# A change to a kernel

A Trainium2 kernel in Tile. Each change is traced through the code before it is run; then its result is given, and at the end why.

## The inputs

From the reference program:

~~~python
kernel_name = 'mk_seq_postln_d1_jaxref_r4_eec7fc'
_drawn_inputs = setup_inputs
def setup_inputs(seed: int=0):
    np.random.seed(seed)
    _w = jnp.asarray
    def _L0_attn_setup():
        import jax, jax.numpy as jnp
        import numpy as np
        B, T, C = (2, 512, 256)
        N_HEAD = 16
        HEAD_DIM = C // N_HEAD
        ATTN_MODE = 'local'
        LOCAL_ATTN_CTX = 64
        def build_mask(n, attn_mode, local_attn_ctx):
            i = jnp.arange(n)[:, None]
            j = jnp.arange(n)[None, :]
            causal = j <= i
            if attn_mode == 'all':
                return causal
            if attn_mode == 'local':
                return causal & (j >= i - local_attn_ctx)
            if attn_mode == 'strided':
                return causal & (j % local_attn_ctx == 0)
            raise ValueError(attn_mode)
        key = jax.random.key(seed)
        k1, k2, k3 = jax.random.split(key, 3)
        s = 0.02
        return {'x': jax.random.normal(k1, (B, T, C), dtype=jnp.float32), 'W_attn': jax.random.normal(k2, (C, 3 * C), dtype=jnp.float32) * s, 'b_attn': jnp.zeros((3 * C,), dtype=jnp.float32), 'W_proj': jax.random.normal(k3, (C, C), dtype=jnp.float32) * s, 'b_proj': jnp.zeros((C,), dtype=jnp.float32)}
    _L0_attn_in = _L0_attn_setup()
    def _L0_ffn_setup():
        import jax, jax.numpy as jnp
        import numpy as np
        LN_EPS = 1e-12
        key = jax.random.key(seed)
        ks = jax.random.split(key, 8)
        B, S, H, I, E = (4, 512, 256, 1024, 8)
        sH = 1.0 / np.sqrt(H)
        sI = 1.0 / np.sqrt(I)
        return {'hidden_states': jax.random.normal(ks[0], (B, S, H), dtype=jnp.float32), 'Wr': jax.random.uniform(ks[1], (E, H), jnp.float32, -sH, sH), 'W1': jax.random.uniform(ks[2], (E, H, I), jnp.float32, -sH, sH), 'b1': jax.random.uniform(ks[3], (E, I), jnp.float32, -sH, sH), 'Wo': jax.random.uniform(ks[4], (I, H), jnp.float32, -sI, sI), 'bo': jax.random.uniform(ks[5], (H,), jnp.float32, -sI, sI), 'gamma': jnp.ones((H,), jnp.float32), 'beta': jnp.zeros((H,), jnp.float32)}
    _L0_ffn_in = _L0_ffn_setup()
    _d = {'L0_attn_x': _L0_attn_in['x'], 'L0_attn_W_attn': _L0_attn_in['W_attn'], 'L0_attn_b_attn': _L0_attn_in['b_attn'], 'L0_attn_W_proj': _L0_attn_in['W_proj'], 'L0_attn_b_proj': _L0_attn_in['b_proj'], 'L0_ffn_Wr': _L0_ffn_in['Wr'], 'L0_ffn_W1': _L0_ffn_in['W1'], 'L0_ffn_b1': _L0_ffn_in['b1'], 'L0_ffn_Wo': _L0_ffn_in['Wo'], 'L0_ffn_bo': _L0_ffn_in['bo'], 'L0_ffn_gamma': _L0_ffn_in['gamma'], 'L0_ffn_beta': _L0_ffn_in['beta']}
    _x0 = _d['L0_attn_x']
    _d['L0_attn_x'] = jax.random.normal(jax.random.fold_in(jax.random.key(seed), 1), (2, 2048, 256), dtype=_x0.dtype)
    del _x0
    return _d
def setup_inputs(seed=0):
    import zlib
    import numpy as np
    out = dict(_drawn_inputs(seed))
    spreads = {'L0_attn_b_attn': (0.0, 0.1),
     'L0_attn_b_proj': (0.0, 0.1),
     'L0_ffn_gamma': (1.0, 0.2),
     'L0_ffn_beta': (0.0, 0.1)}
    factors = {'L0_attn_W_attn': 3.177, 'L0_ffn_b1': 8.0, 'L0_ffn_bo': 5.907}
    for name, (base, spread) in spreads.items():
        noise = np.random.default_rng([zlib.crc32(name.encode()), seed]).standard_normal(out[name].shape)
        drawn = base * np.exp(spread * noise) if base else spread * noise
        out[name] = jnp.asarray(drawn.astype(out[name].dtype))
    for name, factor in factors.items():
        out[name] = (out[name] * factor).astype(out[name].dtype)
    return out
~~~

## The kernel

This version passes the check below. Parts that the changes do not touch are left out, as marked.

~~~python
from contextlib import ExitStack
from functools import partial
import concourse.bass as bass
import concourse.tile as tile
from concourse import mybir
from concourse.bass import ds, ts
from concourse.masks import make_identity
from concourse._compat import with_exitstack
F32 = mybir.dt.float32
BF16 = mybir.dt.bfloat16
I32 = mybir.dt.int32
AF = mybir.ActivationFunctionType
ALU = mybir.AluOpType
AX = mybir.AxisListType
P = 128
CTX = 64
HD = 16
CH = 512
TPC = CH // P
NEG = -1.0e30
GAP = 64
SPLIT = (0, 8, 16, 28, 32)
PIECES = 8
WARM = 16
EARLY = 2
# ... lines 26 to 28 left out
def kernel_body(
    ctx: ExitStack,
# ... lines 31 to 44 left out
):
    nc = tc.nc
    B, T, C = x.shape
    E, _, FF = w1.shape
    KC = C // P
    NH = C // HD
    NT = B * T // P
    TPB = T // P
    NF = FF // P
    NB = (B * T - E) // P + E
    GB = 3
    NA = SPLIT[EARLY] - E + 1
    NFULL = -((E * (P - 1) - B * T) // P)
    ND = NT - NFULL
    NPB = NB - NFULL
    assert C == 256 and NH == 16 and NPB > ND + GB
    xf = x.rearrange("b t c -> (b t) c")
    of = out.rearrange("b t c -> (b t) c")
    const = ctx.enter_context(tc.tile_pool(name="const", bufs=1))
    wpool = ctx.enter_context(tc.tile_pool(name="wpool", bufs=1))
    dram = ctx.enter_context(tc.tile_pool(name="dram", bufs=1, space=bass.MemoryType.DRAM))
    x1_d = dram.tile([B * T, C], F32, name="x1_d")
# ... lines 67 to 77 left out
    fw = ctx.enter_context(tc.tile_pool(name="fw", bufs=1))
    b1_rows = fw.tile([E * NF, P], F32, name="b1_rows")
    b1T = fw.tile([P, E, NF], F32, name="b1T")
    wo_sb = fw.tile([P, NF, C], F32, name="wo_sb")
    bo_bc = fw.tile([P, C], F32, name="bo_bc")
    ga_bc = fw.tile([P, C], F32, name="ga_bc")
    be_bc = fw.tile([P, C], F32, name="be_bc")
    eids, g_idx, s_idx = [], [], []
    for n, name in ((NA, "a"), (NFULL - NA, "b"), (NPB, "c")):
        eids.append(fw.tile([P, n], I32, name=f"eid_{name}"))
    for n, name in ((NA, "a"), (NFULL - NA, "b"), (ND, "c")):
        g_idx.append(fw.tile([P, n], I32, name=f"g_idx_{name}"))
    s_idx = g_idx[0:2] + [fw.tile([P, ND], I32, name="s_idx_c")]
    nblocks = fw.tile([P, 1], I32, name="nblocks")
    begins = fw.tile([P, NPB], I32, name="begins")
    ps_s = ctx.enter_context(tc.tile_pool(name="ps_s", bufs=1, space=bass.MemoryType.PSUM))
    ps_t = ctx.enter_context(tc.tile_pool(name="ps_t", bufs=2, space=bass.MemoryType.PSUM))
    ps_m = ctx.enter_context(tc.tile_pool(name="ps_m", bufs=2, space=bass.MemoryType.PSUM))
    def psum(name):
# ... lines 97 to 103 stand in the diff
    xgs, wbs, bcs, xTs, gTs, phs, pys = {}, {}, {}, {}, {}, {}, {}
    xbos, xbes, experts, picked = {}, {}, {}, {}
    banks_of = {}
    def of_block(tables, b, rows=slice(None)):
        n = 0 if b < NA else 1 if b < NFULL else 2
        at = b - (0, NA, NFULL)[n]
        return tables[n][rows, at : at + 1]
    def gather(b):
        if b < NFULL:
            xg = f6.tile([P, C], F32, tag="xg", name=f"xg_{b}")
        else:
            xg = late["d"].tile([P, C], F32, tag="xd", name=f"xd_{b}")
        nc.gpsimd.indirect_dma_start(
            out=xg,
            out_offset=None,
            in_=x1_d[0 : (SPLIT[EARLY] * P if b < NA else B * T), :],
# ... lines 120 to 122 left out
    def load_weights(b, part=None):
        if part in (None, 0):
# ... lines 125 to 132 left out
        if part is None:
# ... lines 134 to 138 left out
    def residuals(b):
        pool, n = (late["s"], "") if b < NFULL else (late["d"], "d")
        xbos[b] = pool.tile([P, C], F32, tag=f"xbo{n}", name=f"xbo_{b}")
        nc.gpsimd.tensor_tensor(xbos[b], xgs[b], bo_bc, ALU.add)
        xbes[b] = xgs[b] if n else pool.tile([P, C], F32, tag="xbe", name=f"xbe_{b}")
        nc.gpsimd.tensor_tensor(xbes[b], xgs[b], be_bc, ALU.add)
    def turn_in(b):
# ... lines 146 to 149 left out
        if b < NFULL:
            xT = f3.tile([P, KC, P], F32, tag="xgT", name=f"xgT_{b}")
        else:
            xT = late["xT"][:, :, ts(b - NFULL, P)]
        xTs[b] = px, xT
    def keep_in(b):
        px, xT = xTs[b]
        nc.scalar.copy(xT, px[:, 0:C].rearrange("p (k t) -> p k t", k=KC))
    def pick(b):
        at = nc.scalar.value_load(
            begins[0:1, b - NFULL : b - NFULL + 1], min_val=0, max_val=ND * P
        )
        xT = late["x"].tile([P, KC, P], F32, tag="xpT", name=f"xpT_{b}")
        nc.scalar.copy(xT, late["xT"][:, :, ds(at, P)])
        picked[b] = at, xT
    def first_layer(b, units):
        wb, xT = wbs[b], (picked[b][1] if b in picked else xTs[b][1])
        for f in units:
            h = f // (NF // 2)
            if f == 0:
                if b < NFULL:
                    gTs[b] = f2.tile([P, NF, P], F32, tag="gT", name=f"gT_{b}")
                banks_of[b] = 2 * (len(banks_of) % 2)
            if f % (NF // 2) == 0:
                phs[b, h] = ps_s.tile(
                    [P, 4, P], F32, tag=f"s{banks_of[b] + h}", name=f"ph_{b}_{h}"
                )
            for k in range(KC):
                nc.tensor.matmul(
                    phs[b, h][:, f % (NF // 2), :],
                    lhsT=wb[:, k, ts(f, P)], rhs=xT[:, k, :],
                    start=(k == 0), stop=(k == KC - 1),
                )
    def gelus(b, h):
        ph = phs.pop((b, h))
# ... lines 185 to 190 left out
    def second_layer(b):
        gT = gTs.pop(b) if b < NFULL else late["gT"][:, :, ts(b - NFULL, P)]
        py = psum(f"py2_{b}")
        for f in range(NF):
            nc.tensor.matmul(
                py[:, 0:C], lhsT=gT[:, f, :], rhs=wo_sb[:, f, :],
# ... lines 197 to 208 left out
    def finish_block(b, places=s_idx):
        y = late["3"].tile([P, C], F32, tag="y", name=f"y_{b}")
        nc.vector.tensor_tensor(y, pys.pop(b)[:, 0:C], xbos[b], ALU.add)
# ... lines 212 to 219 left out
        res = late["3"].tile([P, C], F32, tag="res", name=f"res_{b}")
        nc.vector.tensor_scalar(res, y, mv[:, 0:1], rs, ALU.subtract, ALU.mult)
        nc.gpsimd.indirect_dma_start(
            out=of[:, :],
            out_offset=bass.IndirectOffsetOnAxis(ap=of_block(places, b), axis=0),
            in_=res,
            in_offset=None,
            bounds_check=B * T - 1,
# ... lines 228 to 230 left out
    with ExitStack() as att:
        aw = att.enter_context(tc.tile_pool(name="aw", bufs=1))
        xp = att.enter_context(tc.tile_pool(name="xp", bufs=2))
        p2 = att.enter_context(tc.tile_pool(name="p2", bufs=2))
        small = att.enter_context(tc.tile_pool(name="small", bufs=4))
        def load_x(c):
            xt = xp.tile([P, TPC, C], F32, tag="xt", name=f"xt_{c}")
            nc.sync.dma_start(
                out=xt, in_=xf[ts(c, CH), :].rearrange("(j p) c -> p j c", p=P)
            )
            return xt
        xts = {0: load_x(0)}
        bst = aw.tile([3 * KC, P], F32, name="bst")
        nc.sync.dma_start(out=bst, in_=b_attn.rearrange("(g p) -> g p", p=P))
        wa = aw.tile([P, KC, 3 * C], F32, name="wa")
        wav = w_attn.rearrange("(k p) f -> p k f", p=P)
        for n in range(3):
            nc.sync.dma_start(out=wa[:, :, ts(n, C)], in_=wav[:, :, ts(n, C)])
        bv_bc = aw.tile([P, C], F32, name="bv_bc")
        nc.sync.dma_start(out=bv_bc, in_=b_attn[2 * C : 3 * C].partition_broadcast(P))
        wrs = aw.tile([E, C], F32, name="wrs")
        nc.sync.dma_start(out=wrs, in_=wr)
        wpj = aw.tile([P, KC, C], F32, name="wpj")
        bp_bc = aw.tile([P, C], F32, name="bp_bc")
# ... lines 255 to 264 left out
        def turn_router():
            pw = psum("pw")
# ... lines 267 to 271 left out
        par_i = aw.tile([P, 1], I32, name="par_i")
        nc.gpsimd.iota(par_i, pattern=[[0, 1]], base=0, channel_multiplier=1)
        nc.vector.tensor_scalar(par_i, par_i, HD, None, ALU.bitwise_and)
        par_f = aw.tile([P, 1], F32, name="par_f")
        nc.vector.tensor_copy(par_f, par_i)
        half = aw.tile([P, 2], F32, name="half")
        unit = HD**-0.5 / HD
        nc.vector.tensor_scalar(half[:, 0:1], par_f, -unit, HD**-0.5, ALU.mult, ALU.add)
        nc.vector.tensor_scalar(half[:, 1:2], par_f, unit, None, ALU.mult)
# ... lines 281 to 288 stand in the diff
            nc.gpsimd.iota(lag_i[part], pattern=[[0, 2], [1, CTX]], base=0, channel_multiplier=-1)
        nc.vector.tensor_copy(row63[:, 0:1], row_i)
        nc.vector.tensor_scalar(row63[:, 0:1], row63[:, 0:1], CTX - 1.0, None, ALU.is_equal)
        nc.vector.tensor_scalar(row63[:, 1:2], row63[:, 0:1], -1.0, 1.0, ALU.mult, ALU.add)
        temps = p2.tile([P, 4, 4, P], F32, tag="pT", name="temps", bufs=1)
        off, lag, one, two = (temps[:, n, 0, :] for n in range(4))
        far = temps[:, 0, 1, :]
        nc.vector.tensor_copy(off, off_i)
        nc.vector.tensor_copy(lag, lag_i.rearrange("p a q -> p (a q)"))
        nc.vector.tensor_scalar(lag, lag, 0.0, row63[:, 0:1], ALU.is_gt, ALU.max)
        m_a = aw.tile([P, P], BF16, name="m_a")
        nc.vector.tensor_scalar(m_a, lag, NEG, None, ALU.mult)
        nc.vector.tensor_scalar(one, off, 0.0, row63[:, 1:2], ALU.is_equal, ALU.mult)
        nc.vector.tensor_scalar(two, off, CTX + 1.0, None, ALU.is_equal)
        nc.vector.tensor_tensor(one, one, two, ALU.subtract)
        nc.vector.tensor_scalar(two, off, 1.5, row63[:, 0:1], ALU.is_gt, ALU.mult)
        nc.vector.tensor_tensor(one, one, two, ALU.add)
        m_b = aw.tile([P, 4, P], BF16, name="m_b")
        nc.vector.tensor_copy(m_b, one.unsqueeze(1).to_broadcast([P, 4, P]))
        m_b = m_b.rearrange("p h c -> p (h c)")
        nc.vector.tensor_scalar(far, off, float(CTX), NEG, ALU.is_gt, ALU.mult)
        nc.vector.tensor_scalar(off, off, 0.0, NEG, ALU.is_lt, ALU.mult)
        nc.vector.tensor_tensor(off, off, far, ALU.add)
        nc.vector.memset(off[low, 0:CTX], NEG)
        m_first = aw.tile([P, 4, P], BF16, name="m_first")
        nc.vector.tensor_copy(m_first, off.unsqueeze(1).to_broadcast([P, 4, P]))
        m_first = m_first.rearrange("p h c -> p (h c)")
        pw = psum("warm")
        for n in range(WARM):
            nc.tensor.transpose(pw[:, 0:P], ident, ident)
        bqkv = aw.tile([P, 3 * KC], F32, name="bqkv")
        pb = psum("pb")
        nc.tensor.transpose(pb[:, 0 : 3 * KC], bst, ident[0 : 3 * KC, 0 : 3 * KC])
        nc.vector.tensor_copy(bqkv, pb[:, 0 : 3 * KC])
        bq1 = aw.tile([P, KC], F32, name="bq1")
# ... lines 324 to 343 stand in the diff
                            lhsT=axT[c][:, k, ts(2 * part + a, P)],
# ... lines 345 to 358 stand in the diff
                ks[c] = p2.tile([P, KC, CTX + CH], F32, tag="k", name=f"k_{c}")
                if first:
                    nc.gpsimd.memset(ks[c][:, :, 0:CTX], 0.0)
                else:
                    nc.gpsimd.tensor_copy(ks[c][:, :, 0:CTX], ks[c - 1][:, :, CH : CH + CTX])
            else:
                vs[c] = p2.tile([P, TPC, NH // 2, 3, HD], F32, tag="v", name=f"v_{c}")
                nc.gpsimd.memset(vs[c][:, :, :, 1, :].rearrange("p j m d -> p (j m) d"), 0.0)
                vh[c] = p2.tile([P, TPC, NH // 2, 3, HD], F32, tag="h", name=f"h_{c}")
                if first:
                    nc.gpsimd.memset(vh[c][0:CTX, 0].rearrange("p m s d -> p (m s d)"), 0.0)
        def keep(c, piece, part):
            pm = pxs.pop((c, piece, part))
            if piece == 0:
                if part == 0:
                    nc.scalar.copy(axT[c][:, part, :], pm)
                else:
                    nc.vector.tensor_copy(axT[c][:, part, :], pm)
            elif piece == 1:
                bias = bqkv[:, part : part + 1]
                if part == 0:
                    nc.scalar.activation(
                        qs[c][:, part, 1, :], pm, AF.Identity,
                        bias=bq1[:, part : part + 1], scale=half[:, 1:2],
                    )
                else:
                    nc.vector.tensor_scalar(
                        qs[c][:, part, 1, :], pm, bias, half[:, 1:2], ALU.add, ALU.mult
                    )
                nc.vector.tensor_scalar(
                    qs[c][:, part, 0, :], pm, bias, half[:, 0:1], ALU.add, ALU.mult
                )
            elif piece == 2:
                f = KC + part
                if part == 0:
                    nc.scalar.activation(
                        ks[c][:, part, CTX : CTX + CH], pm, AF.Identity,
                        bias=bqkv[:, f : f + 1], scale=1.0,
                    )
                else:
                    nc.vector.tensor_scalar(
                        ks[c][:, part, CTX : CTX + CH], pm, bqkv[:, f : f + 1], None, ALU.add
                    )
            else:
                for a in range(2):
                    nc.vector.tensor_tensor(
                        vs[c][:, 2 * part + a, :, 0::2, :],
                        pm[:, ts(a, C)].rearrange("p (m s d) -> p m s d", s=2, d=HD),
# ... lines 407 to 411 left out
                if part == 0 and c % (TPB // TPC) > 0:
                    nc.sync.dma_start(
                        out=h[low, 0].rearrange("p m s d -> p (m s d)"),
                        in_=vs[c - 1][high, TPC - 1].rearrange("p m s d -> p (m s d)"),
                    )
                t0, t1 = 2 * part, 2 * part + 2
                t2 = min(t1 + 1, TPC)
# ... lines 419 to 425 left out
        def scores(i):
            c, j = divmod(i, TPC)
            banks[i] = {}
            for r in range(4):
                sc = ps_s.tile([P, 4, P], F32, tag=f"s{r}", name=f"s_{i}_{r}")
# ... lines 431 to 438 left out
            for g in range(KC):
                for o in range(2):
                    for r in range(4):
                        rows = slice(32 * r, 32 * r + 32)
                        for a in range(2):
                            t0 = j * P + a * CTX
                            nc.tensor.matmul(
                                banks[i][r][a * CTX : (a + 1) * CTX, 2 * g + o, :],
                                lhsT=qs[c][rows, g, o, t0 : t0 + CTX],
# ... lines 448 to 451 left out
        def row_max(i, r):
            if r == 0:
                probs[i] = p2.tile([P, 4, 4, P], F32, tag="pr", name=f"pr_{i}", bufs=3)
                maxes[i] = small.tile([P, 4, 4], F32, tag="nm", name=f"nm_{i}")
            nc.vector.tensor_reduce(maxes[i][:, r, :], banks[i][r], AX.X, ALU.max, negate=True)
# ... lines 457 to 462 left out
        def fold(i, pair):
            pr = probs[i]
            if pair == 0:
                sums[i] = p2.tile([P, NH, P // 2], F32, tag="fd", name=f"fd_{i}")
            fd = sums[i]
            two = slice(2 * pair, 2 * pair + 2)
            nc.gpsimd.tensor_tensor(
                fd[:, 8 * pair : 8 * pair + 8, :],
                pr[:, two, :, 0:CTX].rearrange("p r x c -> p (r x) c"),
                pr[:, two, :, CTX:P].rearrange("p r x c -> p (r x) c"), ALU.add,
            )
            if pair == 1:
                n = P // 4
                while n >= 8:
                    nc.gpsimd.tensor_tensor(
                        fd[:, :, 0:n], fd[:, :, 0:n], fd[:, :, n : 2 * n], ALU.add
                    )
                    n //= 2
# ... lines 481 to 490 stand in the diff
                ri.rearrange("p (r g o) -> p r g o", r=4, g=KC).unsqueeze(4).to_broadcast(
                    [P, 4, KC, 2, HD]
                ),
            )
            rTs[i] = rw
        def turn(i, r):
            if r == 0:
                pTs[i] = p2.tile([P, 4, 4, P], F32, tag="pT", name=f"pT_{i}", bufs=1)
            pt = ps_t.tile([P, 4, P], F32, tag="pt", name=f"pt_{i}_{r}")
# ... lines 500 to 502 left out
        def keep_turned(i, r):
            pt = pts.pop((i, r))
# ... lines 505 to 508 left out
        def weigh(i):
            c, j = divmod(i, TPC)
            pT = pTs.pop(i)
            pa = psum(f"pa_{i}")
            values = [t[c][:, j].rearrange("p m s d -> p m (s d)") for t in (vh, vs)]
            for g in range(KC):
                for a in range(2):
                    for o in range(2):
                        for r in range(4):
                            nc.tensor.matmul(
                                pa[32 * r : 32 * r + 32, g * P + a * CTX : g * P + (a + 1) * CTX],
                                lhsT=values[a][:, 4 * g + r, o * HD : o * HD + 32],
                                rhs=pT[:, r, 2 * g + o, a * CTX : (a + 1) * CTX],
# ... lines 522 to 524 left out
        def keep_weighed(i):
            av = p2.tile([P, KC, P], F32, tag="av", name=f"av_{i}", bufs=3)
            nc.scalar.copy(av.rearrange("p g t -> p (g t)"), pas.pop(i)[:, 0:C])
            avs[i] = av
        def turn_inverse(i):
            pt = ps_t.tile([P, 4, P], F32, tag="pt", name=f"pr1_{i}")
            rw = rTs.pop(i).rearrange("p g r o d -> p g (r o d)")
            for g in range(KC):
                nc.tensor.transpose(pt[:, g, :], rw[:, g, :], ident)
            rTs[i] = pt
        def normalise(i):
            nc.vector.tensor_tensor(avs[i], avs[i], rTs.pop(i)[:, 0:KC, :], ALU.mult)
        def join(i):
            c, j = divmod(i, TPC)
            av = avs.pop(i)
            py = ps_t.tile([P, 4, P], F32, tag="pt", name=f"py_{i}")
            py = py.rearrange("p a b -> p (a b)")
            for k in range(KC):
                nc.tensor.matmul(
                    py[:, 0:C], lhsT=av[:, k, :], rhs=wpj[:, k, :],
                    start=(k == 0), stop=(k == KC - 1),
                )
            s = xbs[c][:, j, :]
            nc.vector.tensor_tensor(s, py[:, 0:C], s, ALU.add)
# ... lines 549 to 552 left out
            norms[i] = mv
        def norm_scale(i):
            mv = norms[i]
            rs = small.tile([P, 1], F32, tag="rs", name=f"rs_{i}")
            nc.gpsimd.tensor_tensor(rs, mv[:, 1:2], eps_block, ALU.add)
            nc.gpsimd.tensor_tensor(rs, rs, minus_half, ALU.pow)
            norms[i] = mv, rs
# ... lines 560 to 566 stand in the diff
            nc.sync.dma_start(out=x1_d[ts(i, P), :], in_=x1)
            x1s[i] = x1
        def turn_x1(i):
            c, j = divmod(i, TPC)
            if j == 0:
                x1Ts[c] = p2.tile([P, TPC, KC, P], F32, tag="x1T", name=f"x1T_{c}", bufs=1)
            pt = ps_t.tile([P, 4, P], F32, tag="pt", name=f"px1_{i}")
            x1 = x1s.pop(i)
            for k in range(KC):
                nc.tensor.transpose(pt[:, k, :], x1[:, ts(k, P)], ident)
            pts[i] = pt
        def keep_x1(i):
            c, j = divmod(i, TPC)
            nc.scalar.copy(x1Ts[c][:, j], pts.pop(i)[:, 0:KC, :])
        def route(c):
            pl = ps_t.tile([P, 4, P], F32, tag="pt", name=f"pl_{c}")
            for k in range(KC):
                for j in range(TPC):
                    nc.tensor.matmul(
# ... lines 586 to 592 stand in the diff
            pl = ps_t.tile([P, 4, P], F32, tag="pt", name=f"pl1_{c}")
            nc.tensor.transpose(pl[:, 0, :], x1Ts.pop(c), ident)
            nc.vector.tensor_copy(
                logits[:, ts(c, TPC), :],
                pl[:, 0, :].rearrange("p (j e) -> p j e", e=32)[:, :, 0:E],
            )
        logits = rt.tile([P, NT, E], F32, name="logits")
        hots, ranks, carry, pads = {}, {}, {}, {}
        lows = rt.tile([P, NT], F32, name="lows")
        highs = rt.tile([P, NT], I32, name="highs")
# ... lines 603 to 609 stand in the diff
            return ti, tf
        def routing_constants():
            e_rank = iota([P, E], [[-1, E]], E, 0, "e_rank")[1]
            e_gap = iota([P, E], [[GAP, E]], 0, 0, "e_gap")[1]
            col = iota([P, P], [[1, P]], 0, 0, "col")
            own = iota([P, 1], [[0, 1]], 0, 1, "own")[1]
            tile1 = iota([P, NT], [[1, NT]], 1, 0, "tile1")[1]
            before = rt.tile([P, P], BF16, name="before")
# ... lines 618 to 622 left out
            ones = rt.tile([P, P], BF16, name="ones")
            nc.gpsimd.memset(ones, 1.0)
            one_e = rt.tile([P, E], F32, name="one_e")
            nc.gpsimd.memset(one_e, 1.0)
            none = rt.tile([P, E], F32, name="none")
            nc.gpsimd.memset(none, 0.0)
            carry[-1] = none
            for n, (t0, t1) in enumerate(lots):
                pads[n] = rt.tile([P, t1 - t0 + 1, E], BF16, name=f"oh_{n}")
                nc.gpsimd.memset(pads[n][:, t1 - t0, :], 0.0)
            return e_rank, col, own, before, ones, one_e, tile1, e_gap
        def hot(n):
# ... lines 635 to 637 left out
            top = rt.tile([P, w], F32, name=f"top_{n}")
            nc.vector.tensor_reduce(top, lg, AX.X, ALU.max)
            yield
            eq = rt.tile([P, w, E], F32, name=f"eq_{n}")
# ... lines 642 to 649 left out
            first = rt.tile([P, w], F32, name=f"first_{n}")
            nc.vector.tensor_reduce(first, eq, AX.X, ALU.max)
            yield
            oh = pads[n]
            nc.vector.tensor_tensor(
                oh[:, 0:w, :], eq, first.unsqueeze(2).to_broadcast([P, w, E]), ALU.is_equal
            )
            hots[n] = oh, first
# ... lines 658 to 674 left out
        def places(n):
# ... lines 676 to 678 left out
            pos = rt.tile([P, w + 1, E], F32, name=f"pos_{n}")
            nc.vector.tensor_tensor(
                pos, ranks.pop(n), carry[n - 1].unsqueeze(1).to_broadcast([P, w + 1, E]),
# ... lines 682 to 685 left out
            sel = rt.tile([P, w, E], F32, name=f"sel_{n}")
            nc.vector.tensor_tensor(sel, pos[:, 0:w, :], oh[:, 0:w, :], ALU.mult)
            yield
            r = rt.tile([P, w], F32, name=f"r_{n}")
            nc.vector.tensor_reduce(r, sel, AX.X, ALU.add)
            yield
            spot = rt.tile([P, w], I32, name=f"spot_{n}")
            nc.vector.tensor_copy(spot, r)
            yield
            low = rt.tile([P, w], I32, name=f"low_{n}")
# ... lines 696 to 701 left out
        def one_hots(engine, t):
            col = consts[1][1]
            pool = rt if t < SPLIT[EARLY] else late["r"]
# ... lines 705 to 707 left out
        def late_one_hots(engine, t0, t1):
# ... lines 709 to 713 left out
        def listed(n, ends):
            b = (NA, NFULL - NA, NPB)[n]
            col = consts[1][1]
            done = (late["r"] if n else rt).tile([P, b, E], F32, name=f"done_{n}")
# ... lines 718 to 724 left out
            ef = rt.tile([P, b], F32, name=f"ef_{n}")
# ... lines 726 to 731 left out
            label = rt.tile([P, b], F32, name=f"label_{n}")
# ... lines 733 to 737 left out
        def marked(n, label, base):
# ... lines 739 to 741 left out
            at = rt.tile([P, w], F32, name=f"at_{n}")
# ... lines 743 to 758 left out
        def marks_of(n, label, at):
# ... lines 760 to 762 left out
            for t in range(0, w, 16):
                some = slice(t, t + 16)
# ... lines 765 to 780 left out
        def table(n):
# ... lines 782 to 793 left out
            if n == 2:
                nc.vector.tensor_copy(s_idx[2], g_idx[2])
                some = slice(ND - GB, ND)
                nc.vector.tensor_scalar(s_idx[2][:, some], g_idx[2][:, some], beyond, None, ALU.add)
        def counted(n, cnt, more):
            whole = rt.tile([P, E], I32, name=f"whole_{n}")
            nc.vector.tensor_scalar(whole, cnt, more, None, ALU.add)
            yield
            nc.vector.tensor_scalar(whole, whole, 7, None, ALU.logical_shift_right)
            yield
            nblk = rt.tile([P, E], F32, name=f"nblk_{n}")
            nc.vector.tensor_copy(nblk, whole)
            yield
            return nblk
        taken = rt.tile([P, E], F32, name="taken")
        def first_blocks():
            one_e = consts[5]
            full = yield from counted(0, carry[EARLY - 1], 0.0)
            ends = rt.tile([P, E], F32, name="ends_0")
# ... lines 813 to 815 left out
            base = rt.tile([P, E], F32, name="base_0")
# ... lines 817 to 823 left out
        def other_blocks():
# ... lines 825 to 828 left out
            ends = rt.tile([P, E], F32, name="ends_1")
# ... lines 830 to 832 left out
            first = rt.tile([P, E], F32, name="first_of")
            nc.vector.tensor_tensor(first, ends, left, ALU.subtract)
            yield
            base = rt.tile([P, E], F32, name="base_1")
            nc.vector.tensor_tensor(base, first, taken, ALU.subtract)
            yield
            yield from marked(1, label, base)
            nc.vector.tensor_scalar(first, first, -1.0, float(NFULL - NA), ALU.mult, ALU.add)
            yield
            nc.vector.scalar_tensor_tensor(first, first, 0.0, left, ALU.max, ALU.min)
            yield
            nc.vector.tensor_tensor(taken, taken, first, ALU.add)
            yield
        beyond = rt.tile([P, 1], F32, name="beyond")
        def rest_blocks():
            one_e, e_gap, col = consts[5], consts[7], consts[1][1]
            cnt = carry[len(lots) - 1]
            names = ("ends_2", "count", "stop", "begin", "base_2")
            ends, count, stop, begin, base = [rt.tile([P, E], F32, name=k) for k in names]
# ... lines 852 to 856 left out
            nc.vector.tensor_scalar(nblocks, ends[:, E - 1 : E], float(NFULL), None, ALU.add)
            yield
            nc.vector.tensor_scalar(
                beyond, ends[:, E - 1 : E], float(NPB - GB), float(2 * B * T),
# ... lines 861 to 863 left out
            nc.vector.scalar_tensor_tensor(count, taken, -float(P), cnt, ALU.mult, ALU.add)
            yield
            nc.vector.tensor_tensor_scan(stop, one_e, count, 0.0, ALU.mult, ALU.add)
            yield
            nc.vector.tensor_tensor(begin, stop, count, ALU.subtract)
# ... lines 869 to 872 left out
            nc.vector.scalar_tensor_tensor(base, base, -float(P), begin, ALU.mult, ALU.add)
# ... lines 874 to 894 left out
            full, place, rank = [rt.tile([P, NT], F32, name=k) for k in ("full", "place", "rk")]
            yield from of_expert(full, taken, 2)
            yield from of_expert(place, begin, 3)
# ... lines 898 to 905 left out
            spot = rt.tile([P, 2, NT], I32, name="late_spot")
# ... lines 907 to 913 left out
            late_lows.append(full)
# ... lines 915 to 920 left out
            n = E * NF
            nc.tensor.transpose(pb1[:, 0, 0:n], b1_rows, ident[0:n, 0:n])
            nc.vector.tensor_copy(b1T.rearrange("p e f -> p (e f)"), pb1[:, 0, 0:n])
        ET = mybir.EngineType
        order = ctx.enter_context(ExitStack())
        order.enter_context(
# ... lines 927 to 937 stand in the diff
                project(0, n, part)
                keep(0, n, part)
            if n == 0:
                load_rest()
        def quick_sums(i, r):
            if r == 0:
# ... lines 944 to 958 stand in the diff
        def rest(task):
            for _ in running[task]:
                pass
        for n in range(len(lots)):
# ... lines 963 to 995 stand in the diff
            row_max(t, 0)
            if i == 0:
                consts = routing_constants()
                for r in range(1, 4):
                    row_max(t, r)
                for r in range(2):
# ... lines 1002 to 1014 stand in the diff
                    fold(t, pair)
                continue
            if i == 3:
                turn_router()
            if u is not None:
# ... lines 1020 to 1036 stand in the diff
                task()
            if u is not None:
                turn(u, 2)
# ... lines 1040 to 1049 stand in the diff
            if w is not None:
                turn_inverse(w)
                normalise(w)
            if t == NT - 1:
# ... lines 1054 to 1062 stand in the diff
            if t < NT - 1:
                fold(t, 1)
            if u is not None:
                keep_weighed(u)
            if z is not None:
                turn_x1(z)
                keep_x1(z)
            if i == TPC:
                load_experts()
            if i == 2 * TPC:
                turn_biases()
            if i >= TPC + 3 and (i - 3) % TPC == 0:
                turn_logits((i - 3) // TPC - 1)
            for task in plan.get(i, ()):
                task()
            if t == NT - 1:
# ... lines 1079 to 1088 stand in the diff
        lot = len(lots) - 2
        tiles = list(range(*lots[lot]))
        norm_scale(z)
        for n in range(4 * (NT - 27), 3 * PIECES):
            load_weights(n // PIECES, n % PIECES)
        turn_in(0)
        keep_in(0)
# ... lines 1096 to 1109 left out
        norm(z)
        join(w)
        norm_scale(w)
# ... lines 1113 to 1124 left out
        rest(("hot", lot))
        rank(lot)
        norm(w)
        some(("places", lot), 1)
# ... lines 1129 to 1131 left out
        norm_scale(u)
# ... lines 1133 to 1137 left out
        norm(u)
        rest(("places", lot))
# ... lines 1140 to 1142 left out
        route(NT // TPC - 1)
# ... lines 1144 to 1148 left out
        turn_logits(NT // TPC - 1)
        second_layer(0)
    late["s"] = ctx.enter_context(tc.tile_pool(name="fls", bufs=4))
    late["r"] = ctx.enter_context(tc.tile_pool(name="flr", bufs=1))
    late["3"] = ctx.enter_context(tc.tile_pool(name="fl3", bufs=3))
    late["d"] = ctx.enter_context(tc.tile_pool(name="fld", bufs=ND))
    late["x"] = ctx.enter_context(tc.tile_pool(name="flx", bufs=3))
    late["xT"] = late["r"].tile([P, KC, (ND + 1) * P], F32, name="late_xT")
    late["gT"] = late["r"].tile([P, NF, (ND + 1) * P], F32, name="late_gT")
# ... lines 1158 to 1167 stand in the diff
        if at < len(line):
            load_weights(line[at])
    def block(b):
        last = finish_block(b - 1)
        next(last)
        for task in beside.get((b, 0), ()):
            task()
        if b + 3 < NFULL:
            gather(b + 3)
        if b + 1 < NFULL:
# ... lines 1178 to 1180 left out
        next(last)
        next(last)
        next(last)
        for task in beside.get((b, 1), ()):
            task()
        if b + 1 < NFULL:
# ... lines 1187 to 1189 left out
        if b + 2 < NFULL:
            turn_in(b + 2)
            keep_in(b + 2)
        for n in firsts[b]:
            if n >= NFULL:
# ... lines 1195 to 1198 left out
        n = b - begin + 1 + NFULL
        if NFULL <= n < NFULL + ND:
# ... lines 1201 to 1203 left out
        for m in firsts.get(b + 1, ()):
            if m >= NFULL:
                pick(m)
        next(last)
        for task in beside.get((b, 2), ()):
            task()
        if begin - 2 <= b < begin - 2 + ND:
            gather(b - begin + 2 + NFULL)
        second_layer(b)
    lot = len(lots) - 1
    beside = {
        (1, 0): [partial(rest, ("hot", lot))],
        (1, 2): [partial(rank, lot)] + [partial(one_hots, nc.gpsimd, t) for t in tiles[:4:2]],
        (2, 0): [partial(rest, ("places", lot))],
        (2, 1): [partial(one_hots, nc.vector, t) for t in range(*lots[lot], 2)]
        + [partial(some, "others", 3)],
        (2, 2): [partial(one_hots, nc.gpsimd, t) for t in tiles[4:8:2]],
        (3, 0): [partial(some, "others", 6)],
        (3, 1): [partial(some, "others", 9)],
        (3, 2): [partial(one_hots, nc.gpsimd, t) for t in tiles[8::2]],
# ... lines 1224 to 1240 stand in the diff
        )
    beside[8, 2] = [partial(nc.gpsimd.memset, late["xT"][:, :, ND * P :], 0.0)]
    def close(blocks, places):
        last = iter(())
        for b in blocks:
            if b not in pys:
                second_layer(b)
            this = finish_block(b, places)
            next(this)
            next(this)
            next(last, None)
            next(this)
            next(this)
            last = this
        next(last)
# ... lines 1256 to 1258 left out
    for b in range(1, NFULL):
        block(b)
    close(range(NFULL - 1, NT), s_idx)
    order.close()
    needed = nc.values_load(nblocks[0:1, 0:1], min_val=0, max_val=NB)
    with tc.If(needed > main):
        with tc.manual_schedule(engines={ET.PE, ET.DVE, ET.Activation, ET.Pool, ET.SP}):
            for b in range(main, NB):
                load_weights(b)
                pick(b)
            for b in range(main, NB):
# ... lines 1270 to 1272 left out
            close(range(NT - GB, NT), g_idx)
# ... lines 1274 to 1278 left out
def kernel(**inputs):
# ... lines 1280 to 1286 left out
    for name in _INS:
        a = _np.ascontiguousarray(inputs[name])
        arrays[f"in_{name}_dram"] = a
        args.append(nc.dram_tensor(f"in_{name}_dram", a.shape, _mybir.dt.from_np(a.dtype), kind="ExternalInput").ap())
    for i, (shape, dtype) in enumerate(_OUTS):
        dt = _mybir.dt.from_np(_np.dtype(dtype))
        args.append(nc.dram_tensor(f"out_{i}_dram", shape, dt, kind="ExternalOutput").ap())
# ... lines 1294 to 1298 left out
~~~

## The check

Each version is built for the chip and then run in the instruction-level simulator with its race detector on. The run must end, and the outputs must be finite and agree with the reference within bounds. A version can fail by a data race, a semaphore race, a deadlock, NaN or inf, wrong values, a read of memory that it has not written, or a refusal by the build. The simulator fills memory that was never written with NaN and refuses most reads of bytes that still belong to an earlier tile. Tile gives a tile its slot at its first write; tiles of one tag take their slots in the order in which the code first writes them, while other ready work may be reordered; a deadlock over slots is found when the kernel is built.

## Change 1, to the kernel above

~~~diff
--- before.py
+++ after.py
@@ -97,7 +97,7 @@
         return ps_m.tile([P, 512], F32, tag="pm", name=name)
     f2 = ctx.enter_context(tc.tile_pool(name="f2", bufs=2))
     f3 = ctx.enter_context(tc.tile_pool(name="f3", bufs=3))
-    f6 = ctx.enter_context(tc.tile_pool(name="f6", bufs=5))
+    f6 = ctx.enter_context(tc.tile_pool(name="f6", bufs=4))
     fs = ctx.enter_context(tc.tile_pool(name="fs", bufs=4))
     late = {}
     rt = ctx.enter_context(tc.tile_pool(name="rt", bufs=1))
@@ -281,8 +281,9 @@
         low, high = slice(0, CTX), slice(CTX, P)
         row63 = aw.tile([P, 2], F32, name="row63")
         row_i = aw.tile([P, 1], I32, name="row_i")
-        off_i = aw.tile([P, P], I32, name="off_i")
-        lag_i = aw.tile([P, 2, CTX], I32, name="lag_i")
+        tempi = p2.tile([P, 4, 4, P], I32, tag="pr", name="tempi", bufs=3)
+        off_i = tempi[:, 0, 0, :]
+        lag_i = tempi[:, 0, 1, :].rearrange("p (a q) -> p a q", a=2)
         for part in (low, high):
             nc.gpsimd.iota(row_i[part], pattern=[[0, 1]], base=0, channel_multiplier=1)
             nc.gpsimd.iota(off_i[part], pattern=[[1, P]], base=0, channel_multiplier=-1)
@@ -324,20 +325,22 @@
         nc.vector.tensor_scalar(bq1, bqkv[:, 0:KC], half[:, 1:2], None, ALU.mult)
         qs, ks, vs, vh, xbs, axT, x1s, x1Ts, pxs = {}, {}, {}, {}, {}, {}, {}, {}, {}
         pts, banks, probs, maxes, sums, pTs, pas, rTs, avs, norms = [{} for _ in range(10)]
-        def project(c, piece, part):
-            pm = psum(f"pj_{c}_{piece}_{part}")
+        def project(c, piece, part, halves=(0, 1)):
+            if halves[0] == 0:
+                pxs[c, piece, part] = psum(f"pj_{c}_{piece}_{part}")
+            pm = pxs[c, piece, part]
             if piece == 0:
                 for j in range(TPC):
                     nc.tensor.transpose(pm[:, ts(j, P)], xts[c][:, j, ts(part, P)], ident)
             elif piece in (1, 2):
                 f = (piece - 1) * KC + part
-                for k in range(KC):
+                for k in halves:
                     nc.tensor.matmul(
                         pm, lhsT=wa[:, k, ts(f, P)], rhs=axT[c][:, k, :],
                         start=(k == 0), stop=(k == KC - 1),
                     )
             else:
-                for a in range(2):
+                for a in halves:
                     for k in range(KC):
                         nc.tensor.matmul(
                             pm[:, ts(a, C)],
@@ -345,14 +348,10 @@
                             rhs=wa[:, k, 2 * C : 3 * C],
                             start=(k == 0), stop=(k == KC - 1),
                         )
-            pxs[c, piece, part] = pm
         def prepare(c, piece):
             first = c % (TPB // TPC) == 0
             if piece == 0:
-                if c + 1 < B * T // CH:
-                    xts[c + 1] = load_x(c + 1)
-                axT[c] = p2.tile([P, KC, CH], F32, tag="xT", name=f"xT_{c}", bufs=1)
-                xbs[c] = xp.tile([P, TPC, C], F32, tag="xb", name=f"xb_{c}")
+                axT[c] = p2.tile([P, KC, CH], F32, tag="xT", name=f"xT_{c}")
             elif piece == 1:
                 qs[c] = p2.tile([P, KC, 2, CH], F32, tag="q", name=f"q_{c}")
             elif piece == 2:
@@ -481,10 +480,13 @@
         def inverse(i):
             sm = small.tile([P, NH], F32, tag="sm", name=f"sm_{i}")
             nc.vector.tensor_reduce(sm, sums.pop(i)[:, :, 0:8], AX.X, ALU.add)
-            spread_inverse(i, sm)
-        def spread_inverse(i, sm):
+            invert(i, sm)
+        def invert(i, sm):
             ri = small.tile([P, NH], F32, tag="ri", name=f"ri_{i}")
             nc.vector.reciprocal(ri, sm)
+            rTs[i] = ri
+        def spread_inverse(i):
+            ri = rTs.pop(i)
             rw = p2.tile([P, KC, 4, 2, HD], F32, tag="rw", name=f"rw_{i}")
             nc.gpsimd.tensor_copy(
                 rw.rearrange("p g r o d -> p r g o d"),
@@ -560,7 +562,7 @@
         def norm(i):
             c, j = divmod(i, TPC)
             mv, rs = norms.pop(i)
-            x1 = xp.tile([P, C], F32, tag="x1", name=f"x1_{i}", bufs=3)
+            x1 = xp.tile([P, C], F32, tag="x1", name=f"x1_{i}")
             nc.vector.tensor_scalar(
                 x1, xbs[c][:, j, :], mv[:, 0:1], rs, ALU.subtract, ALU.mult
             )
@@ -586,7 +588,7 @@
                         pl[32 * j : 32 * j + 32, 0, :], lhsT=wrT[:, k, :], rhs=x1Ts[c][:, j, k, :],
                         start=(k == 0), stop=(k == KC - 1),
                     )
-            lT = p2.tile([P, P], F32, tag="lT", name=f"lT_{c}")
+            lT = p2.tile([P, P], F32, tag="lT", name=f"lT_{c}", bufs=1)
             nc.scalar.copy(lT, pl[:, 0, :])
             x1Ts[c] = lT
         def turn_logits(c):
@@ -603,7 +605,11 @@
         rows, late_rows, late_lows = {}, {}, []
         lots = list(zip(SPLIT[:-1], SPLIT[1:]))
         def iota(shape, pattern, base, cm, name):
-            ti = rt.tile(shape, I32, name=f"{name}_i")
+            if shape == [P, P]:
+                ti = p2.tile([P, NH, P // 2], I32, tag="fd", name=f"{name}_i")
+                ti = ti.rearrange("p a b -> p (a b)")[:, 0:P]
+            else:
+                ti = rt.tile(shape, I32, name=f"{name}_i")
             nc.gpsimd.iota(ti, pattern=pattern, base=base, channel_multiplier=cm)
             tf = rt.tile(shape, F32, name=name)
             nc.gpsimd.tensor_copy(tf, ti)
@@ -927,11 +933,14 @@
             tc.manual_schedule(engines={ET.PE, ET.DVE, ET.Activation, ET.Pool, ET.SP})
         )
         def add_bias(c, tiles=TPC, first=0):
+            if first == 0:
+                xbs[c] = xp.tile([P, TPC, C], F32, tag="xb", name=f"xb_{c}")
             some = slice(first, first + tiles)
             nc.gpsimd.tensor_tensor(
                 xbs[c][:, some], xts[c][:, some],
                 bp_bc.unsqueeze(1).to_broadcast([P, tiles, C]), ALU.add,
             )
+        xts[1] = load_x(1)
         for n in range(3):
             prepare(0, n)
             for part in range(2):
@@ -944,15 +953,27 @@
                 sums[i] = small.tile([P, NH], F32, tag="sm", name=f"sm_{i}")
             nc.vector.tensor_reduce(sums[i][:, ts(r, 4)], probs[i][:, r], AX.X, ALU.add)
             if r == 3:
-                spread_inverse(i, sums.pop(i))
-        parts = [(c, n, p) for c in range(1, NT // TPC) for n in range(TPC) for p in range(2)]
-        work, at = {0: parts[:4]}, 4
-        for i in range(1, NT - 2):
-            count = 2 if i < NT - TPC - 4 else 1
-            work[i] = parts[at : at + count]
-            at += count
-        assert at == len(parts)
-        plan, spread, running = {}, {}, {}
+                invert(i, sums.pop(i))
+                spread_inverse(i)
+        parts = [(c, n, p) for c in range(1, NT // TPC) for n in range(1, TPC) for p in range(2)]
+        line = iter(parts[2:])
+        def whole():
+            return next(line) + ((0, 1),)
+        work = {i: [None, None] for i in range(NT)}
+        for i in range(1, NT - 1):
+            c = i // TPC + (1 if i % TPC == 0 else 2)
+            if i % 2 == 0 and c < NT // TPC:
+                work[i] = [(c, 0, 0 if i % TPC else 1, (0, 1)), whole()]
+            elif i == 3 or NT - 7 <= i < NT - 3:
+                one = next(line)
+                work[i] = [one + ((0,),), one + ((1,),)]
+            elif i == NT - 3:
+                one = next(line)
+                work[i][1], work[i + 1][1] = one + ((0,),), one + ((1,),)
+            elif i < NT - 3:
+                work[i] = [whole(), whole()]
+        assert next(line, None) is None
+        plan, spread, early, running = {}, {}, {}, {}
         def some(task, count):
             for _ in range(count):
                 next(running[task], None)
@@ -963,33 +984,29 @@
             running["hot", n], running["places", n] = hot(n), places(n)
         running["first"], running["others"] = first_blocks(), other_blocks()
         running["rest"] = rest_blocks()
-        def put(at, *call):
-            plan.setdefault(at, []).append(partial(*call))
+        def put(at, *call, to=plan):
+            to.setdefault(at, []).append(partial(*call))
         for n, (t0, t1) in enumerate(lots[:EARLY]):
             at = t1 + 4
-            put(at, some, ("hot", n), 3)
-            put(at + 1, rest, ("hot", n))
+            put(at, some, ("hot", n), 3, to=early)
+            put(at + 1, rest, ("hot", n), to=early)
             put(at + 2, rank, n)
             put(at + 2, some, ("places", n), 1)
-            put(at + 3, some, ("places", n), 3)
-            put(at + 4, rest, ("places", n))
+            put(at + 3, some, ("places", n), 3, to=early)
+            put(at + 4, rest, ("places", n), to=early)
             for t in range(t0, t1, 2):
                 spread[at + 5 + (t - t0) // 2] = [partial(one_hots, nc.gpsimd, t)]
-        at = SPLIT[EARLY] + 6
-        for n in range(7):
-            put(at + n, some, "first", 1 if n < 3 else 3)
-        put(at + 7, rest, "first")
-        put(at + 8, table, 0)
+        at = SPLIT[EARLY] + 7
+        for n in range(6):
+            put(at + n, some, "first", 3 if n < 5 else 2, to=early)
+        put(at + 6, rest, "first", to=early)
+        put(at + 7, table, 0)
         for n in range(4 * (NT - 27)):
             put(27 + n // 4, load_weights, n // PIECES, n % PIECES)
         put(NT - 1, some, ("hot", EARLY), 3)
         for i in range(NT):
             t, u, w, z = (n if n >= 0 else None for n in range(i, i - 4, -1))
-            todo = work.get(i, [])
-            slots = [None] * (2 - len(todo)) + todo
-            for part in todo:
-                if part[2] == 0 and i > 0:
-                    prepare(*part[:2])
+            slots = work[i]
             if w is not None:
                 inverse(w)
             scores(t)
@@ -1002,13 +1019,14 @@
                     exps(t, r)
                 for n in ((0, 3), (1, 0), (1, 1)):
                     prepare(*n)
-                for part in [(0, 3, 0), (0, 3, 1)] + todo[:2]:
+                for part in ((0, 3, 0), (0, 3, 1), (1, 0, 0), (1, 0, 1)):
                     project(*part)
                     keep(*part)
                 add_bias(0)
+                xts[2] = load_x(2)
                 for r in range(2, 4):
                     exps(t, r)
-                for part in todo[2:]:
+                for part in parts[:2]:
                     project(*part)
                     keep(*part)
                 for pair in range(2):
@@ -1020,17 +1038,31 @@
                 turn(u, 0)
                 keep_turned(u, 0)
                 turn(u, 1)
+            if z is not None:
+                norm_scale(z)
+            if w is not None:
+                spread_inverse(w)
+            for part in slots:
+                if part and part[2] == 0 and part[3][0] == 0:
+                    prepare(*part[:2])
+            if i >= TPC - 1 and i % TPC in (0, TPC - 1):
+                c = (i + 1) // TPC
+                if c < NT // TPC:
+                    add_bias(c, 2, 2 if i % TPC == 0 else 0)
+                if i % TPC == 0 and c + 2 < NT // TPC:
+                    xts[c + 2] = load_x(c + 2)
             exps(t, 0)
             row_max(t, 1)
             if u is not None:
                 keep_turned(u, 1)
             if z is not None:
-                norm_scale(z)
+                norm(z)
             if slots[0]:
                 project(*slots[0])
             exps(t, 1)
             row_max(t, 2)
-            row_max(t, 3)
+            if slots[0]:
+                row_max(t, 3)
             if t < NT - 1:
                 fold(t, 0)
             for task in spread.get(i, ()):
@@ -1040,10 +1072,10 @@
                 keep_turned(u, 2)
                 turn(u, 3)
                 keep_turned(u, 3)
-            if slots[0]:
-                keep(*slots[0])
-            if z is not None:
-                norm(z)
+            if not slots[0]:
+                row_max(t, 3)
+            if slots[0] and slots[0][3][-1] == 1:
+                keep(*slots[0][:3])
             exps(t, 2)
             if slots[1]:
                 project(*slots[1])
@@ -1054,9 +1086,12 @@
                 for b in range(2):
                     gather(b)
                 inverse(u)
+                spread_inverse(u)
                 quick_sums(t, 0)
-            if slots[1]:
-                keep(*slots[1])
+            for task in early.get(i, ()):
+                task()
+            if slots[1] and slots[1][3][-1] == 1:
+                keep(*slots[1][:3])
             if u is not None:
                 weigh(u)
             exps(t, 3)
@@ -1079,10 +1114,6 @@
                 quick_sums(t, 1)
             if w is not None:
                 join(w)
-            if i >= NT - TPC:
-                add_bias(i // TPC, 1, i % TPC)
-            elif todo[-1:] and todo[-1][1:] == (3, 1):
-                add_bias(todo[-1][0])
             if z is not None and z % TPC == TPC - 1:
                 route(z // TPC)
         u, w, z = NT - 1, NT - 2, NT - 3
@@ -1158,10 +1189,13 @@
     main = NB - GB
     firsts = {b: [b + 1] for b in range(-1, NFULL - 1)}
     firsts[NFULL - 1] = []
-    begin = 2 * NFULL - main + 1
+    begin = 2 * NFULL - main + 2
+    at = NFULL
     for b in range(begin, NFULL):
-        firsts[b].append(b - begin + NFULL)
-    firsts[NFULL - 1].append(main - 1)
+        n = 2 if b >= NFULL - 2 else 1
+        firsts[b] += range(at, at + n)
+        at += n
+    assert at == main
     line = [b for n in sorted(firsts) for b in firsts[n]]
     def first_done(b):
         at = line.index(b) + 3
@@ -1224,17 +1258,16 @@
         (4, 0): [partial(some, "others", 3)],
         (4, 1): [partial(rest, "others")],
         (5, 2): [partial(table, 1)],
-        (13, 0): [partial(table, 2)],
+        (14, 0): [partial(table, 2)],
     }
     for b in range(5, 10):
         beside[b, 0] = [partial(some, "rest", 4)]
         beside[b, 1] = [partial(some, "rest", 6)]
     beside[9, 1] = [partial(rest, "rest")]
-    for b in range(10, 13):
+    for b in range(10, 14):
         at = 8 * (b - 10)
         beside[b, 0] = [partial(late_one_hots, nc.vector, at, at + 3)]
         beside[b, 1] = [partial(late_one_hots, nc.vector, at + 3, at + 8)]
-        beside[b, 2] = [partial(late_one_hots, nc.gpsimd, 3 * b - 6, min(3 * b - 3, NT))]
     for b in range(4, 8):
         beside.setdefault((b, 2), []).append(
             partial(nc.gpsimd.memset, late["gT"][:, 2 * b - 8 : 2 * b - 6, (ND - GB) * P :], 0.0)
~~~

### Trace

1. Hunks in order:
- `f6` bufs 5→4 (tag xg).
- `off_i`, `lag_i` become views of `tempi` (p2, tag pr).
- `project` gains `halves`; its PSUM tile is kept in `pxs`.
- `prepare` piece 0 loses the x load and `xbs`; `axT` goes from 1 to 2 buffers.
- `inverse` splits into `invert` and `spread_inverse`.
- x1 bufs 3→2; lT bufs 2→1.
- The [P, P] iota borrows tag fd.
- `add_bias` creates `xbs`; x loads become explicit.
- `work` is rebuilt; `early` is added; the loop body is reordered.
- `begin` becomes one larger and `firsts` changes; the late one-hots all go to vector, and table 2 moves to (14, 0).

2. Constants: NT = 32, TPC = 4, NB = 4088//128 + 8 = 39, NFULL = 25, ND = 7, NPB = 14, GB = 3, main = 36, NA = 9.

3. Space per partition: xg −1024, off_i −512, lag_i −512, axT +4096, x1 −1024, lT −512, col_i −512. The sum is 0 bytes, so the attention phase needs no more than before, and the later phase needs less.

4. Is gather(b+3) with four xg slots a deadlock? It takes the slot of block b−1. In `block(b)`, `last = finish_block(b - 1); next(last)` reads `xbos[b-1]` first, so `residuals(b-1)`, the last visible xg reader, was issued earlier, as was `turn_in(b-1)`. The slot can be released before the gather. Late blocks use tag xd.

5. tempi: [P,4,4,P] I32 has the size of pr. It fills slot 0, pr_0 and pr_1 take the others, and pr_2 waits on the `tensor_copy` calls into off and lag, which are issued in setup. The views are [P,128] and [P,2,64], matching the iota patterns on 64 partitions.

6. col_i in fd: fd_0 takes the second slot, and fd_1 takes col_i's after the Pool `tensor_copy(tf, ti)`. Every printed later use is `consts[1][1]`, the float copy in `rt`. The lines building `before` are left out.

7. Count of `work`: parts has 7·3·2 = 42 entries, 2 of them done at i = 0, leaving 40. Even i 2..24 take 12; odd i 1..23 except 3 take 22; i = 3 takes 1; i = 25..28 take 4; i = 29 takes 1. The total is 40 and the assert holds. Piece 0: i = 2 gives (2,0,0), i = 4 (2,0,1), i = 22 (7,0,0), i = 24 (7,0,1); at i = 26 c = 8 drops out.

8. Are chunks ready in time? i = 1 finishes k of chunk 1, i = 2 and 3 finish v, and `scores(4)` follows. At i = 4 slot 0 is (2,0,1), whose `keep` precedes `project(*slots[1])` of (2,1,0), so axT[2] is complete. Chunk 7: q by i = 25, k by 27, v part 0 at 28, part 1 at 29/30. `weigh(28)` at i = 29 and `weigh(29)` at i = 30 need tiles 0 and 1; `weigh(30)` at i = 31 comes after the keep at i = 30.

9. Does the half-projected bank clash across i = 29 and 30? pj_7_3_1 holds one of two pm slots from i = 29. `weigh(28)` takes the other and `keep_weighed` frees it. At i = 30 the second half and its keep precede `weigh(29)`, so no cycle arises. For piece 3 the second start clears only written-bits over the bank, as the Trainium skill's PSUM page states, and the first half's group is already closed. For pieces 1 and 2 the open group is alone in its bank, and only k = 0 has start.

10. Tuple shapes: `one + ((0,),)` has four fields, and `slots[0][3][-1] == 1` keeps only on the last half. `prepare` runs once, on `part[3][0] == 0`.

11. Slots of prepared tiles: axT_2 (i = 2) replaces axT_0, last read at i = 0. q_2 (i = 4) replaces q_0, last read by `scores(3)`. k_2 comes at i = 5. v_2 (i = 7) replaces v_0, read by `weigh(3)` at 4 and the halo DMA at 2.

12. x and xb: `xts[2]` loads after `add_bias(0)`. At i = 4 `add_bias(1,2,2)` precedes load 3, which is projected at i = 6. xb_2 is written at i = 7, after `norm(3)` at i = 6. `join(4)` at i = 6 reads what i = 3 wrote; `join(6)` at i = 8 what i = 4 wrote. c = 7 gets its biases at 27 and 28.

13. x1 with two slots: x1_z replaces x1_{z−2}, whose `turn_x1` and store were issued two trips earlier. After the loop, x1_31 needs x1_29's slot, so `norm(u)` waits for `turn_x1(29)`; with `turn_x1(29)` issued before `norm(u)` this closes no cycle. Those calls lie in left-out lines. They sit between `norm(z)` and `norm(u)` in natural order, but this is not visible.

14. lT: `route(0)` at i = 6, `turn_logits(0)` at 7, `route(1)` at 10. `route(6)` at 30 is read at 31, before `route(7)`.

15. Does `spread_inverse` find its value? `rTs[w] = ri` is set in `inverse(w)`, popped by the spread, and replaced by rw before `turn_inverse(w)`. The last trip calls both for u, and `quick_sums` calls both.

16. `row_max(t, 3)`: both branches come before `exps(t, 2)`, and so before `exps(t, 3)`.

17. early: lot 1's hot starts at i = 20, with logits from i = 19. Places rest at 24 comes before that trip's `first` steps; one_hots run at 25..28. `first` starts at 23, one trip after the rank and first places step at 22. By 27 it has made 15 steps against 12 before, so the eids needed by `load_weights` are no later. Rest is at 29 and table at 30, unchanged.

18. Late blocks: begin = 16. b = 16..22 give 25..31, b = 23 gives 32 and 33, b = 24 gives 34 and 35; at = 36. One-hots at 10..13 cover 0..31. Table 2 at (14,0) precedes gather(25) at the end of block 14, and tile 25 is turned in block 15 before pick(25). Pick k comes in block 15+k, when late tiles 0..k are kept, and a start is at most 128k. Picking 34 and 35 takes the xpT slots of 31 and 32, both consumed by then.

19. No fault was found. The riskiest new access is x1's reuse after the loop; in the loop `x1s.pop(i)` in `turn_x1(z)` closes it, while the tail rests on unseen lines. The forecast is a pass.

Verdict before the run: it passes the check (chance of passing: 86 in 100).

### Result

The version passed the check.

## Why change 1 passed

A near version read memory that it had not written, or went out of bounds:

~~~text
RuntimeError: Attempt to read data for sbuf tensor logits_209 (id: 46) accessed memory that's partially uninitialized
~~~

From that version to this one:

~~~diff
--- before.py
+++ after.py
@@ -1004,5 +1004,5 @@
         for n in range(4 * (NT - 27)):
             put(27 + n // 4, load_weights, n // PIECES, n % PIECES)
-        put(NT - 1, some, ("hot", EARLY), 3, to=early)
+        put(NT - 1, some, ("hot", EARLY), 3)
         for i in range(NT):
             t, u, w, z = (n if n >= 0 else None for n in range(i, i - 4, -1))
~~~

`hot(2)` reduces over the logits of lot 2, tiles 16 to 27, from `SPLIT = (0, 8, 16, 28, 32)`. The last of these, tiles 24 to 27, are written by `turn_logits(6)`, which the loop calls when `i >= TPC + 3 and (i - 3) % TPC == 0`, at i = 31. In that trip the `early` tasks run before `weigh(u)`, `turn_logits` after it, and the `plan` tasks directly after `turn_logits`. The line `put(NT - 1, some, ("hot", EARLY), 3)` defaults to `plan`, so the reduction follows the write.

The near version added `to=early` to this line alone. The reduction is then issued ahead of `turn_logits(6)`, and the message reports a read of partly uninitialized `logits_209`: tiles 16 to 23 were written by then, 24 to 27 were not. The lines defining `lg` are left out, but the message names the tensor.

Lots 0 and 1 may use `early`: their `hot` starts at `t1 + 4`, i = 12 and 20, one trip after `turn_logits(1)` at 11 and `turn_logits(3)` at 19. Lot 2 starts at 31, which is `t1 + 3`, the writer's own trip. The deciding rule, that a read must be issued after its write, comes from the code's order and the message.

The trace in hindsight. The forecast was right. Step 17 came nearest, with "logits from i=19" for lot 1, but neither lot 0 nor lot 2's `hot` at `NT - 1` was compared with `turn_logits`; step 14 even places that call at 31.

Step 18 is false in "Pick k comes in block 15+k": 33 is picked in block 22 and 34 and 35 in block 23, since `firsts[23]` and `firsts[24]` hold two late blocks each. All seven late tiles are kept by block 21, so nothing breaks.

Step 13 rested on left-out tail lines, as did step 6 on those building `before` and step 17 on when the expert ids are ready. The pass settles these for the simulator; on a chip, not run.

To carry over. When tasks move to an earlier point of a loop trip, compare each task's trip with the trip and place of the call that writes its input; a task sharing the writer's trip must stay behind that call.
